# A change to a kernel

A Trainium2 kernel in raw Bass. Each change is traced through the code before it is run; then its result is given, and at the end why.

## The inputs

The reference program's inputs, by name, type and shape:

~~~text
x: float32 [64, 64, 1024]
itok_B_0_15: int32 [64]
itok_B_1_14: int32 [64]
L0_cond_weights: float32 [16, 64, 64]
L0_ffn_router_w: float32 [8, 1024]
L0_ffn_router_b: float32 [8]
L0_ffn_A: float32 [8, 16, 1024]
L0_ffn_Bm: float32 [8, 1024, 16]
L1_cond_weight: float32 [16, 1024, 1024]
L1_ffn_base_w: float32 [1024, 1024]
L1_ffn_base_b: float32 [1024]
L1_ffn_A: float32 [64, 1024]
L1_ffn_B: float32 [16, 1024, 64]
L1_ffn_router_w: float32 [16, 1024]
~~~

## The kernel

This version passes the check below. Parts that the changes do not touch are left out, as marked.

~~~python
from contextlib import ExitStack
import concourse.bass as bass
from concourse import mybir
F32 = mybir.dt.float32
F32R = mybir.dt.float32r
I32 = mybir.dt.int32
ALU = mybir.AluOpType
ACT = mybir.ActivationFunctionType
AX = mybir.AxisListType
P = 128
NB, C, D = 64, 64, 1024
KC = D // P
NW = 16
E0, R0 = 8, 16
E1, R1 = 16, 64
# ... lines 16 to 18 left out
GB = 4
GR = GB * C
GT = GR // P
NG = NB // GB
XRING = 6
NS = NG // 2
GS = 2 * GT
PAIRS_MAX = (NB + NW) // 2
SLOTS = 2 * PAIRS_MAX + 16
# ... lines 28 to 31 left out
TOK = NB * C
NX = 2 * TOK // P + E1
FIRST = 8
# ... lines 35 to 39 left out
DRING = 4
FRING = 4
HRING = 8
# ... lines 43 to 49 left out
T_ALONE = T_PLAN + NW + 1
T_BATCH = T_ALONE + SLOTS // 2
T_END = T_BATCH + NB
# ... lines 53 to 60 left out
    def __init__(self, engine, sem, value=0):
        self.engine, self.sem, self.value = engine, sem, value
# ... lines 63 to 70 left out
def build(nc, xT, id0, id1, w0, p0T, rb0, b0T, w1T, baseT, q1T, bias1, out):
# ... lines 72 to 77 left out
    with ctx:
        def sem(name):
            return ctx.enter_context(nc.semaphore(name))
# ... lines 81 to 92 left out
        experts = w[:, :, :, :].rearrange("p a k d -> p (a k d)")
        ident = sb(ctx, "ident", [P, P])
        before = sb(ctx, "before", [P, P], F32R)
# ... lines 96 to 110 left out
        etab = sb(ctx, "etab", [1, NX], I32)
        with ExitStack() as s:
# ... lines 113 to 115 left out
            w0tab = sb(s, "w0tab", [P, NW * C])
            w0blk = [sb(s, f"w0blk{i}", [P, GT, P]) for i in range(2)]
            zsb = sb(s, "zsb", [P, GT, Z0])
            hw0 = sb(s, "hw0", [P, GS, E0 * R0])
# ... lines 120 to 128 left out
        with ExitStack() as s:
            held = [sb(s, f"held{i}", [P, D]) for i in range(HELD)]
            dl = [sb(s, f"dl{i}", [P, D]) for i in range(DRING)]
# ... lines 132 to 145 left out
        with ExitStack() as s:
            b0_hi = sb(s, "b0_hi", [P, D], F32R)
            b0_lo = sb(s, "b0_lo", [P, D], F32R)
            h0_hi = sb(s, "h0_hi", [P, 2 * GR], F32R)
            h0_lo = sb(s, "h0_lo", [P, 2 * GR], F32R)
# ... lines 151 to 157 left out
        with ExitStack() as s:
            lg = sb(s, "lg", [P, NT, E1])
            rt = sb(s, "rt", [P, 6, NT, E1])
            hot = sb(s, "hot", [P, NT, E1], F32R)
            hot_sum = sb(s, "hot_sum", [P, E1], F32R)
            etab_f = sb(s, "etab_f", [1, NX])
            rv = sb(s, "rv", [P, 9, NT])
            ev = sb(s, "ev", [P, 5, E1])
        with ExitStack() as s:
            hwn = [sb(s, f"hwn{i}", [P, Z2]) for i in range(HRING)]
            hwh = sb(s, "hwh", [P, 2, 2, P], F32R)
            hwl = sb(s, "hwl", [P, 2, 2, P], F32R)
        def kept_home(t):
            return held[t - FAR] if FAR <= t < FAR + HELD else nat[t % 2]
        psum = ctx.enter_context(nc.psum_tensor("psum", [P, 8 * 512], F32))
        def bank(i, n=1):
# ... lines 174 to 183 stand in the diff
        rbias_in = sem("rbias_in")
        b0_in = sem("b0_in")
        xg_first = [sem(f"xg_first{i}") for i in range(2)]
        id1_in = sem("id1_in")
        w0_in = sem("w0_in")
# ... lines 189 to 192 left out
        iota_done = sem("iota_done")
        ident_done = sem("ident_done")
        index_chain = sem("index_chain")
        gate_chain = sem("gate_chain")
# ... lines 197 to 202 stand in the diff
        blk_zero = sem("blk_zero")
        blk_ready = sem("blk_ready")
        z_done = sem("z_done")
        z_copied = sem("z_copied")
# ... lines 207 to 211 left out
        h0_hi_done = sem("h0_hi_done")
        h0_lo_done = sem("h0_lo_done")
        o_done = sem("o_done")
# ... lines 215 to 256 left out
        hwn_in = [sem(f"hwn_in{i}") for i in range(HRING)]
        hwT_done = sem("hwT_done")
        hwh_done = sem("hwh_done")
        hwl_done = sem("hwl_done")
        x_done = sem("x_done")
        dl_dve = sem("dl_dve")
        dl_act = sem("dl_act")
        dl_out = [sem(f"dl_out{i}") for i in range(DRING)]
# ... lines 265 to 293 left out
        m_f = idx[0:NB, 352:352 + SLOTS]
        r_f = idx[0:NW, 448:448 + NW + 1]
        g_f = idx[0:NW, 480:480 + NW + 2]
        rows_f = idx[0:1, 512:512 + T_END]
# ... lines 298 to 323 left out
        fill_ps = bank(6)[0:1, 320:320 + SLOTS]
        home_ps = bank(6)[0:NB, 416:416 + NW + 2]
        batch_ps = bank(6)[0:1, 440:440 + NB]
        block = ctx.enter_context(nc.Block())
        def w_used(e):
            return e.value_load(table[0:1, T_USED:T_USED + 1], min_val=1, max_val=NW)
        def start_of(e, u):
            return e.value_load(table[0:1, bass.ds(T_START + u, 1)], min_val=0, max_val=PAIRS_MAX)
        def xp_of(j, total, ks, b=slice(0, 2)):
            return xp[:, bass.ds(slot_of(j, total), 1), b, ks, :].rearrange("p a b i c -> p (a b) i c")
        def alone(e, j):
            return e.value_load(table[0:1, bass.ds(T_ALONE + j, 1)], min_val=0, max_val=1)
        def slot_of(j, total):
            return (j + total) % 2
        def yps_of(j, total, h):
            return psum[:, bass.ds((slot_of(j, total) * 2 + 3 + h) * 512, 512)]
        def plan_of(e, u):
            w = e.value_load(table[0:1, bass.ds(T_PLAN + u, 1)], min_val=0, max_val=(1 << 14) - 1)
# ... lines 342 to 345 left out
        def _(sp):
            def load_x(g, slot):
                sp.dma_start(xg[slot][:, :, :], xT[bass.ds(g, 1), :, :, :].rearrange("g p i r -> p (g i) r")
                             ).then_inc(xg_in[slot], 16)
            for q in range(2):
# ... lines 351 to 356 stand in the diff
                load_x(g, g)
            sp.dma_start(q1raw[:, :, :], q1T).then_inc(const_in, 16)
            sp.dma_start(bias[:, :], bias1).then_inc(const_in, 16)
            for g in range(4, XRING):
                load_x(g, g)
            def store_x(g):
                sp.wait_ge(x1_added, 4 * g + 4)
                sp.dma_start(x1s[g * GB:(g + 1) * GB, :, :].rearrange("b p (i c) -> p b i c", c=C),
                             x1g[g % 2][:, :, :, :]).then_inc(x1_out[g % 2], 16)
            for g in range(NG):
                store_x(g)
                if g + XRING < NG:
                    load_x(g + XRING, g % XRING)
            for s in range(2):
                sp.wait_ge(x1_out[s], 16 + 16 * (NG // 2))
            sp.wait_ge(table_ready, 1)
            used = w_used(sp)
            total = start_of(sp, used)
            def load_pair(j):
                for h in range(2):
                    b = sp.value_load(table[0:1, bass.ds(T_LOAD + 2 * j + h, 1)], min_val=0, max_val=2 * NB + SLOTS - 1)
                    sp.dma_start(xp[:, bass.ds(slot_of(j, total), 1), h, :, :].rearrange("p a i c -> p (a i) c"),
                                 acts[bass.ds(b, 1), :, :].rearrange("b p (i c) -> p (b i) c", c=C)
                                 ).then_inc(xp_in, 16)
            def store_pair(j):
# ... lines 382 to 388 left out
                for h in range(2):
                    sp.dma_start(rhs[bass.ds(home[h], 1), :, :].rearrange("b c z -> (b c) z"),
                                 rhl[h * C:(h + 1) * C, :]).then_inc(rh_out, 16)
# ... lines 392 to 397 left out
            sp.dma_start(rawb[:, 1, :], baseT[0, :, HALF:D]).then_inc(rawb_in, 16)
# ... lines 399 to 441 left out
            for s in range(NX):
                sp.wait_ge(dl_dve, s + 1)
                sp.wait_ge(dl_act, s + 1)
                sp.dma_start(dls[s * P:(s + 1) * P, :], dl[s % DRING][:, :]).then_inc(dl_out[s % DRING], 16)
# ... lines 446 to 449 left out
            sp.wait_ge(x_done, 2 * NX)
# ... lines 451 to 499 left out
        def _(pool):
# ... lines 501 to 513 left out
            pool.memset(ident[:, :], 0.0).then_inc(ident_done, 1)
# ... lines 515 to 524 left out
            pool.wait_ge(w0_in, 16 * 3)
            def w0_block(g, slot):
                for m in range(GT):
                    for h in range(2):
                        a = pool.value_load(ids0[0:1, bass.ds(g * GB + m * 2 + h, 1)], min_val=0, max_val=NW - 1)
                        last = pool.tensor_copy(w0blk[slot][h * C:(h + 1) * C, m, h * C:(h + 1) * C],
                                                w0tab[h * C:(h + 1) * C, bass.ds(a * C, C)])
                        last.then_inc(blk_ready, 1)
# ... lines 533 to 540 left out
            pool.wait_ge(table_ready, 1)
# ... lines 542 to 551 left out
            pool.wait_ge(const_split, 2)
            pool.wait_ge(x1_added, 4 * (2 * XRING))
            for h in range(2):
# ... lines 555 to 557 left out
                pool.dma_start(xp[:, bass.ds(slot_of(0, total), 1), h, :, :].rearrange("p a i c -> p (a i) c"),
                               x1s[bass.ds(b, 1), :, :].rearrange("b p (i c) -> p (b i) c", c=C)).then_inc(xp_first, 16)
            for s in range(2):
                pool.wait_ge(x1_out[s], 16 + 16 * (NG // 2))
# ... lines 562 to 568 left out
            for s in range(NX):
                if s >= HRING:
                    pool.wait_ge(hwT_done, (s - HRING) // 2 + 1)
                pool.indirect_dma_start(
                    hwn[s % HRING][:, :], None, rhs[0:NB, :, :].rearrange("b c z -> (b c) z"),
                    bass.IndirectOffsetOnAxis(ap=rows[:, s:s + 1], axis=0)).then_inc(hwn_in[s % HRING], 16)
            for a in range(DRING):
                pool.wait_ge(dl_out[a], 16 * ((NX + DRING - 1 - a) // DRING))
            for f in range(NT):
# ... lines 578 to 580 left out
                for k, g in enumerate((ga, gb)):
                    pool.indirect_dma_start(
                        g[f % FRING][:, :], None, dls[:, :],
                        bass.IndirectOffsetOnAxis(ap=slots[:, k * NT + t:k * NT + t + 1], axis=0)
                    ).then_inc(g_in[f % FRING], 16)
        @block.scalar
        def _(act):
            act.dma_start(id_i, id1.rearrange("(b a) -> b a", a=1)).then_inc(id1_in, 16)
# ... lines 589 to 597 stand in the diff
            def z_copy(g):
                act.wait_ge(z_done, g + 1)
                act.activation(zsb[:, :, :], z_ps, ACT.Copy).then_inc(z_copied, 1)
            def two_groups(n):
# ... lines 602 to 622 stand in the diff
                    act.wait_ge(xp_first, 32)
                else:
                    act.wait_ge(xp_in, 32 * j)
                act.activation(xp_hi[:, ks, :].rearrange("p i (b c) -> p b i c", b=2), xp_of(j, total, ks),
                               ACT.Copy).then_inc(xp_hi_done, 1)
            def y_copy(j, alone):
                act.wait_ge(yT_done, 2 * j + 2)
                if alone:
                    for h in range(2):
                        last = act.activation(yp[0:C, h * 512:(h + 1) * 512], yps_of(j, total, h)[C:P, :], ACT.Copy)
                    last.then_inc(yp_act, 1)
                else:
                    act.activation(yp[:, 0:512], yps_of(j, total, 0), ACT.Copy).then_inc(yp_act, 1)
            def y_turned(v):
                for half in range(2):
                    ks = slice(half * KC // 2, (half + 1) * KC // 2)
# ... lines 639 to 641 left out
                    act.activation(yq_hi[:, ks, :], bank(half).rearrange("p (i r) -> p i r", r=P), ACT.Copy
# ... lines 643 to 650 left out
            def base_high(j):
                with act.If(j < PARTS):
# ... lines 653 to 656 left out
                    act.activation(part, home, ACT.Copy).then_inc(base_hi_done, 1)
            def rh_part(v):
                act.wait_ge(rh_done, v + 2)
                act.wait_ge(rhl_ready, 2 * v + 1)
                act.activation(rht[:, :], rh_ps[:, Z1:2 * Z1], ACT.Copy).then_inc(rht_ready, 1)
            def step(j, lone, u_next=None):
                def w_chunks(chunks):
                    if u_next is not None:
                        for i in chunks:
                            act.wait_ge(mm_done, KC * j + i + 1)
                            act.wait_ge(raw_in[i], 16 * u_next + 16)
                            act.activation(w_hi[:, i, :], raw[:, i, :], ACT.Copy).then_inc(w_hi_done, 1)
# ... lines 669 to 683 left out
            act.wait_ge(table_ready, 1)
            act.wait_ge(const_split, 2)
# ... lines 686 to 689 left out
            for s in range(2):
                act.wait_ge(x1_out[s], 16 + 16 * (NG // 2))
# ... lines 692 to 699 left out
            def y_high(t, q):
# ... lines 701 to 706 left out
                ks = slice(2 * q, 2 * q + 2)
                act.activation(xp_hi[:, ks, :].rearrange("p i (b c) -> p b i c", b=2), xp[:, t % 2, :, ks, :], ACT.Copy
                               ).then_inc(yh_done, 1)
            def keep(t):
# ... lines 711 to 714 left out
                for h in range(2):
                    act.activation(home[:, h * 512:(h + 1) * 512], bank(3 + 2 * (t % 2) + h), ACT.Copy
                                   ).then_inc(kept_done, 1)
            def expert_high(i):
                act.wait_ge(raw_in[i], used * 16 + 16)
                for h in range(2):
                    ps, e = slice(h * R1, (h + 1) * R1), 2 * i + h
                    act.activation(experts[ps, e * D:(e + 1) * D], raw[ps, i, :], ACT.Copy).then_inc(exp_hi_done, 1)
            def hw_high(m):
# ... lines 724 to 730 stand in the diff
            expert_high(1)
            for q in range(4):
                y_high(1, q)
                expert_high(2 + q)
            act.wait_ge(yT_out, total * 32 + 64)
            keep(0)
            expert_high(6)
# ... lines 738 to 743 stand in the diff
                    act.wait_ge(shift1, 1)
# ... lines 745 to 756 stand in the diff
                    if n % 4 == 3:
                        y_high(t + 1, n // 4)
                    if n == 15:
                        keep(t)
            def x1_biased(f):
                act.wait_ge(x1t_in[f % FRING], 32 * (f // FRING) + 32)
                x = x1t[f % FRING]
                for i in range(KC):
                    last = act.activation(x[:, :, i, :], x[:, :, i, :], ACT.Identity, bias=bias[:, i:i + 1])
                last.then_inc(x1b_done, 1)
# ... lines 767 to 777 left out
        def _(dve):
# ... lines 779 to 798 left out
            def index_2():
# ... lines 800 to 815 left out
                link(ts(pos_f, pos_f, 2.0, -1.0, ALU.mult, ALU.add))
# ... lines 817 to 821 left out
                link(ts(part16_f, part_f[0:NW, :], float(NW), None, ALU.subtract))
                ts(g_f, iota_f[0:NW, 0:NW + 2], pos_f, None, ALU.is_gt).then_inc(idx_dve, 1)
            def index_3():
# ... lines 825 to 829 left out
                link(tt(home_f, home_f, q_f, ALU.add))
# ... lines 831 to 833 left out
                link(dve.scalar_tensor_tensor(out=slot_f, in0=first_f, scalar=2.0, in1=q_f,
                                              op0=ALU.mult, op1=ALU.add))
                link(ts(later_f, q_f, 0.0, None, ALU.is_gt))
# ... lines 837 to 845 stand in the diff
                    link(dve.scalar_tensor_tensor(out=plan, in0=more, scalar=64.0, in1=value,
                                                  op0=ALU.mult, op1=ALU.add))
                link(ts(last_f, iota_f[0:1, 1:NW + 2], rows_f[:, T_USED:T_PLAN], 8192.0, ALU.is_equal, ALU.mult))
# ... lines 849 to 859 stand in the diff
                link(ts(slot_iota, slot_iota, float(NB), None, ALU.add))
                link(tt(slot_iota, slot_iota, m_f[0:1, :], ALU.mult))
                link(tt(rows_f[:, T_LOAD:T_STORE], rows_f[:, T_LOAD:T_STORE], slot_iota, ALU.add))
                dve.tensor_copy(table[0:1, :], rows_f).then_inc(table_ready, 1)
            def second_layer_constants():
                link(ts(desc1[:, :], iota_f[:, 0:E1], -1.0, float(E1), ALU.mult, ALU.add))
                link(dve.tensor_copy(iota[:, :], iota_i))
                link(ts(tok[:, :], iota_f[:, 0:NT], float(P), part_f, ALU.mult, ALU.add))
                link(ts(tok[:, :], tok[:, :], 1.0, None, ALU.add))
# ... lines 869 to 871 left out
                tt(q2[:, :, Z1:2 * Z1], q1raw[:, :, :], q2[:, :, 0:Z1].bitcast(F32), ALU.subtract
                   ).then_inc(const_split, 1)
            def gates(link, n, desc, shift_sem, exp_sem, turn, eps):
# ... lines 875 to 878 left out
                tt(sh, lg, bcast(mx, 2, n), ALU.subtract).then_inc(shift_sem, 1)
# ... lines 880 to 889 left out
                link(tt(oh2, oh1, oh2, ALU.add))
# ... lines 891 to 893 left out
                if eps:
                    link(dve.reduce_sum(zz, e, AX.X))
                    link(dve.scalar_tensor_tensor(out=s, in0=zz, scalar=eps, in1=s, op0=ALU.mult, op1=ALU.add))
# ... lines 897 to 900 left out
            def gates0(n):
                ln = Chain(dve, gate_chain, n * CH0)
                dve.wait_ge(yz_done, 2 * n + 2)
                for k in range(2):
                    ln(tt(sm[:, 2, k * GT:(k + 1) * GT, 0:E0], yz_ps[k][:, :, 0:E0], bcast(rbias[:, :], 1, GT), ALU.add))
                w = gates(ln, E0, desc0, shift0, exp0, n + 1, None)
                assert ln.value == (n + 1) * CH0
                for m in range(GS):
# ... lines 909 to 917 stand in the diff
                    dve.wait_ge(x1_out[g % 2], (g - g % 2) * 8 + 16)
                for q in (2 * part, 2 * part + 1):
                    dve.wait_ge(o_done, 4 * g + q + 1)
                    ks = slice(2 * q, 2 * q + 2)
                    tt(x1g[g % 2][:, :, ks, :].rearrange("p b i c -> p i b c"),
                       bank(3 + q).rearrange("p (i b c) -> p i b c", i=2, b=GB),
                       x[:, ks, :].rearrange("p i (b c) -> p i b c", b=GB), ALU.add).then_inc(x1_added, 1)
            def w_low(n, i):
                dve.wait_ge(w_hi_done, n * KC + i + 1)
                tt(w_lo[:, i, :], raw[:, i, :], w_hi[:, i, :].bitcast(F32), ALU.subtract).then_inc(w_lo_done, 1)
            index_0()
            for m in range(GS):
                link(ts(desc0[:, m, :], iota_f[:, 0:E0], -1.0, float(E0), ALU.mult, ALU.add))
# ... lines 931 to 956 stand in the diff
                with dve.If(one > 0):
                    dve.wait_ge(xp_hi_done, 2 * j + half + 1)
                    tt(xp_hi[:, ks, C:P], xp_of(j, total, ks, slice(0, 1)).rearrange("p b i c -> p (b i) c"),
                       xp_hi[:, ks, 0:C].bitcast(F32),
                       ALU.subtract).then_inc(xp_lo_done, 1)
                with dve.Else():
                    dve.wait_ge(xp_hi_done, 2 * j + half + 1)
                    tt(xp_lo[:, ks, :].rearrange("p i (b c) -> p b i c", b=2), xp_of(j, total, ks),
                       xp_hi[:, ks, :].bitcast(F32).rearrange("p i (b c) -> p b i c", b=2), ALU.subtract
                       ).then_inc(xp_lo_done, 1)
            def y_copy(j, alone):
                if alone:
                    dve.wait_ge(yp_act, j + 2)
                    for h in range(2):
                        hs = slice(h * 512, (h + 1) * 512)
                        last = tt(yp[0:C, hs], yps_of(j, total, h)[0:C, :], yp[0:C, hs], ALU.add)
                    last.then_inc(yp_dve, 1)
# ... lines 974 to 977 left out
            def y_turned(v, half):
                ks = slice(half * KC // 2, (half + 1) * KC // 2)
                dve.wait_ge(yq_hi_done, 2 * v + half + 1)
                tt(yq_lo[:, ks, :], bank(half).rearrange("p (i r) -> p i r", r=P), yq_hi[:, ks, :].bitcast(F32),
                   ALU.subtract).then_inc(yq_lo_done, 1)
            def base_low(j):
                with dve.If(j < PARTS):
# ... lines 985 to 989 left out
                    tt(low, home, high.bitcast(F32), ALU.subtract).then_inc(base_lo_done, 1)
            def rh_sum(v):
                dve.wait_ge(rht_ready, v + 1)
                dve.wait_ge(rh_out, 32 * v + 32)
                tt(rhl[:, 0:2 * R1].rearrange("p (a r) -> p a r", a=2), bcast(rh_ps[:, 0:R1], 1, 2),
                   bcast(rht[:, 0:R1], 1, 2), ALU.add).then_inc(rhl_ready, 1)
                tt(rhl[:, 2 * R1:Z2], rh_ps[:, R1:Z1], rht[:, R1:Z1], ALU.add).then_inc(rhl_ready, 1)
# ... lines 997 to 1016 left out
            dve.wait_ge(table_ready, 1)
# ... lines 1018 to 1022 left out
            for s in range(2):
                dve.wait_ge(x1_out[s], 16 + 16 * (NG // 2))
# ... lines 1025 to 1039 left out
            def expert_low(i):
                for h in range(2):
                    ps, other, e = slice(h * R1, (h + 1) * R1), slice((1 - h) * R1, (2 - h) * R1), 2 * i + h
                    dve.wait_ge(exp_hi_done, e + 1)
                    tt(experts[other, e * D:(e + 1) * D], raw[ps, i, :], experts[ps, e * D:(e + 1) * D].bitcast(F32),
                       ALU.subtract).then_inc(exp_lo_done, 1)
            rl = Chain(dve, route_chain)
# ... lines 1047 to 1051 left out
            def choose_first():
                dve.wait_ge(lg_in, 16)
                rl(dve.reduce_max(mx, lg[:, :, :], AX.X))
                tt(sh, lg[:, :, :], bcast(mx, 2, E1), ALU.subtract).then_inc(shift1, 1)
# ... lines 1056 to 1100 left out
            def tile_of_rows():
                rl(tt(hot_a[:, :, :], bcast(iota[:, 0:NX], 1, 2 * NT), bcast(place_f[:, 0, :], 2, NX), ALU.is_equal))
                for k in range(2):
                    ks = slice(k * NT, (k + 1) * NT)
                    tt(hot_a[:, ks, :], hot_a[:, ks, :].bitcast(F32), bcast(tok[:, :], 2, NX), ALU.mult
# ... lines 1106 to 1111 left out
            def slot_rows():
                spread = rt[:, 2, 0:NX // E1, :].rearrange("p t e -> p (t e)")
                dve.wait_ge(hot_b_used, 8)
                found = bank(7)[:, 0:NX]
                rl(ts(spread, found, 0.0, tok[:, 0:1], ALU.is_equal, ALU.mult))
                dve.scalar_tensor_tensor(out=rows[:, :], in0=found, scalar=-1.0, in1=spread, op0=ALU.add, op1=ALU.add
                                         ).then_inc(rows_done, 1)
            def expert_past(h):
                n = NX // 2
                past = rt[0:1, 0:2, :, :].rearrange("p a t e -> p (a t e)")[:, 0:n * E1].rearrange(
                    "p (s e) -> p s e", e=E1)
                if h == 0:
                    rl(tt(upto, off, tiles, ALU.add))
# ... lines 1125 to 1135 stand in the diff
            expert_low(1)
            for q in range(4):
                y_low(1, q)
                expert_low(2 + q)
# ... lines 1140 to 1162 left out
                if n in (3, 5):
                    expert_past((n - 3) // 2)
                if n % 2 == 1:
                    y_low(7, n // 2)
# ... lines 1167 to 1179 stand in the diff
                    if n % 4 == 3:
                        y_low(t + 1, n // 4)
            def add_experts(f):
                t = ORDER[f]
                a = f % FRING
                dve.wait_ge(g_in[a], 32 * (f // FRING) + 32)
                if t < KEPT:
# ... lines 1187 to 1194 left out
                    dve.scalar_tensor_tensor(out=fin[a][:, :], in0=ga[a][:, :], scalar=g1[:, t:t + 1], in1=base,
                                             op0=ALU.mult, op1=ALU.add).then_inc(n1_done, 1)
                    dve.wait_ge(n1_done, sum(i < KEPT for i in ORDER[:f + 1]))
                elif t == NT - 1:
                    dve.wait_ge(ft_done, 2 * (f - FRING) + 2)
                    for h in range(2):
# ... lines 1201 to 1206 left out
                        dve.scalar_tensor_tensor(out=fin[a][:, hs], in0=gb[a][:, hs], scalar=g2[:, t:t + 1],
                                                 in1=fin[a][:, hs], op0=ALU.mult, op1=ALU.add).then_inc(n2_done, 1)
# ... lines 1209 to 1219 left out
                dve.scalar_tensor_tensor(out=fin[a][:, :], in0=gb[a][:, :], scalar=g2[:, t:t + 1], in1=fin[a][:, :],
                                         op0=ALU.mult, op1=ALU.add).then_inc(n2_done, 1)
            def finish(f):
                dve.wait_ge(x1b_done, f + 1)
                for h in range(2):
# ... lines 1225 to 1227 left out
                    tt(x, turned(f, h).rearrange("p (i b c) -> p i b c", b=2, c=C), x, ALU.add).then_inc(out_ready, 1)
# ... lines 1229 to 1241 left out
        def _(pe):
            mm = pe.matmul
            def index_sums(n):
                pe.wait_ge(idx_dve, n)
                if n == 1:
                    last = mm(prefix_ps, before_f, hot_f, start=True, stop=True)
                elif n == 2:
                    mm(npb_ps, ones_f, hot_even_f, start=True, stop=True)
                    mm(npc_ps, hot_f, even_f, start=True, stop=True)
                    last = mm(nseq_ps, hot_f, ones_f[:, 0:1], start=True, stop=True)
                elif n == 3:
                    mm(pos_ps, hotT_f, pos_f, start=True, stop=True)
                    mm(start_ps, npw_f, g_f, start=True, stop=True)
                    mm(odd_ps, hotT_f, odd_f, start=True, stop=True)
                    last = mm(home_ps, nsw_f, g_f, start=True, stop=True)
                else:
                    mm(rows_ps[:, T_LOAD:T_STORE], part_f[0:NB, :], m_f, start=True, stop=True)
                    mm(rows_ps[:, T_STORE:T_ADAPTER], home_f, m_f, start=True, stop=True)
                    mm(rows_ps[:, T_ADAPTER:T_START], part16_f, r_f, start=True, stop=True)
                    mm(rows_ps[:, T_START:T_ODD], np_f, g_f, start=True, stop=True)
                    mm(rows_ps[:, T_ODD:T_USED], odd_f, r_f, start=True, stop=True)
                    mm(rows_ps[:, T_USED:T_PLAN], used_f, ones_f[0:NW, 0:1], start=True, stop=True)
                    mm(fill_ps, ones_f[:, 0:1], m_f, start=True, stop=True)
                    last = mm(batch_ps, part_f[0:NB, :], home_hot_f, start=True, stop=True)
                last.then_inc(idx_pe, 1)
# ... lines 1267 to 1270 left out
            def z_of(g, m):
                slot = g % XRING
                if m == 0:
                    pe.wait_ge(xg_in[slot], g // XRING * 16 + (16 if slot else 0))
                    pe.wait_ge(z_copied, g)
                for i in range(KC):
                    last = mm(z_ps[:, m, :], xg[slot][:, i, m * P:(m + 1) * P], p0[:, i, :],
                              start=i == 0, stop=i == KC - 1)
                if m == GT - 1:
                    last.then_inc(z_done, 1)
            def first_z(q):
                pe.wait_ge(p0_in[q], 16)
                pe.wait_ge(xg_first[q], 16)
                for i in range(q * KC // 2, (q + 1) * KC // 2):
                    for m in range(GT):
                        last = mm(z_ps[:, m, :], xg[0][:, i, m * P:(m + 1) * P], p0[:, i, :],
                                  start=i == 0 and m == 0, stop=i == KC - 1, skip_group_check=True)
                if q == 1:
                    last.then_inc(z_done, 1)
            def y_of(g):
                pe.wait_ge(z_copied, g + 1)
                pe.wait_ge(blk_ready, 4 * g + 4)
                if g >= 2:
                    pe.wait_ge(hw0_ready, GS * (g // 2))
                for m in range(GT):
# ... lines 1296 to 1333 stand in the diff
            first_z(1)
# ... lines 1335 to 1344 stand in the diff
            pe.wait_ge(table_ready, 1)
            def turn(v):
                pe.wait_ge(yp_act, v + 1)
# ... lines 1348 to 1350 left out
                for i in range(KC):
                    last = pe.transpose(psum[:, i * P:(i + 1) * P], yp[:, i * P:(i + 1) * P], ident[:, :])
                    if i % (KC // 2) == KC // 2 - 1:
                        last.then_inc(yT_done, 1)
            def rh_of(v):
                pe.wait_ge(yq_lo_done, 2 * v + 3)
                pe.wait_ge(rhl_ready, 2 * v + 1)
                for i in range(KC):
                    mm(rh_ps, yq_hi[:, i, :], q2[:, i, :], start=i == 0, stop=False, skip_group_check=True)
                    last = mm(rh_ps[:, 0:Z1], yq_lo[:, i, :], q2[:, i, 0:Z1], start=False, stop=i == KC - 1,
                              skip_group_check=True)
                last.then_inc(rh_done, 1)
            def y_of_pair(j, n_w, two):
                for i in range(KC):
# ... lines 1365 to 1367 left out
                    for h in range(2):
                        hs = slice(h * 512, (h + 1) * 512)
                        yps = yps_of(j, total, h)
                        if two:
                            last = split_product(yps, xp_hi[:, i, :], xp_lo[:, i, :],
                                                 w_hi[:, i, hs], w_lo[:, i, hs], i == 0, i == KC - 1)
                        else:
                            mm(yps, xp_hi[:, i, :], w_hi[:, i, hs], start=i == 0, stop=False,
                               skip_group_check=True)
                            last = mm(yps, xp_hi[:, i, :], w_lo[:, i, hs], start=False, stop=i == KC - 1,
                                      skip_group_check=True)
                    last.then_inc(mm_done, 1)
# ... lines 1380 to 1383 left out
            pe.wait_ge(const_split, 2)
# ... lines 1385 to 1394 left out
            def base_part(t, n):
# ... lines 1396 to 1406 left out
                hs = slice(h * 512, (h + 1) * 512)
                last = split_product(bank(3 + 2 * (t % 2) + h), xp_hi[:, k, :], xp_lo[:, k, :],
                                     base_hi[:, k, hs], base_lo[:, k, hs], k == 0, k == KC - 1)
                if n % 4 == 3:
                    last.then_inc(y_used, 1)
            def rank_sums():
                pe.wait_ge(hot_ready, 1)
                mm(bank(0), before[:, :], hot[:, :, :].rearrange("p t e -> p (t e)"), start=True, stop=False,
                   skip_group_check=True)
                for t in range(NT - 1):
                    mm(bank(0)[:, (t + 1) * E1:NT * E1].rearrange("p (t e) -> p t e", e=E1), ones[:, :],
                       bcast(hot[:, t, :], 1, NT - 1 - t), start=False, stop=t == NT - 2, skip_group_check=True)
                mm(bank(1)[:, 0:E1], ones[:, :], hot_sum[:, :], start=True, stop=True).then_inc(sums_done, 1)
            def row_sums(n):
# ... lines 1421 to 1423 left out
                for i in range(8):
                    kt = 8 * n + i
                    last = mm(bank(7)[:, 0:NX], hot_b[n % 2][:, i, :], hot_a[:, kt, :], start=kt == 0,
# ... lines 1427 to 1449 stand in the diff
                if f >= 2 and part.start == 0:
                    pe.wait_ge(out_ready, 2 * f - 2)
                for i in range(KC)[part]:
                    last = pe.transpose(turned(f, i // 4)[:, (i % 4) * P:(i % 4 + 1) * P],
                                        fin[f % FRING][:, i * P:(i + 1) * P], ident[:, :])
                    if i % 4 == 3:
                        last.then_inc(ft_done, 1)
            for t in range(FIRST):
                for n in range(16):
                    base_part(t, n)
                    if t == 0 and n == 1:
                        turn(total)
                    if t == 0 and n == 5:
# ... lines 1463 to 1478 stand in the diff
                    turn_hw(s // 2 + 1)
            f = 0
            for i in range(LAST):
                now = finishes(i)
                for n in range(16):
# ... lines 1484 to 1486 left out
                    if i == LAST - 1 and n == 14:
                        turn_out(NT - 1, slice(0, KC // 2))
                f += len(now)
            turn_out(f, slice(KC // 2, KC))
def kernel(**inputs):
# ... lines 1492 to 1496 left out
    experts_b = a["L1_ffn_B"].transpose(0, 2, 1).reshape(1, E1 * R1, D)
# ... lines 1498 to 1513 left out
    for name, array in arrays.items():
        array = np.ascontiguousarray(array)
        feeds[name] = array
        args.append(nc.dram_tensor(name, array.shape, mybir.dt.from_np(array.dtype), kind="ExternalInput").ap())
# ... lines 1518 to 1521 left out
~~~

## The check

Each version is built for the chip and then run in the instruction-level simulator with its race detector on. The run must end, and the outputs must be finite and agree with the reference within bounds. A version can fail by a data race, a semaphore race, a deadlock, NaN or inf, wrong values, a read of memory that it has not written, or a refusal by the build. The simulator fills memory that was never written with NaN and refuses most reads of bytes that still belong to an earlier tile. The race detector takes semaphore waits and drains, with what follows from them, as order. Queue order serves between TensorE's matmuls and transposes, except in the row-tile case below; on another engine it does not order a compute instruction's write after an earlier compute instruction's read, whatever the distance. It also counts as data races, when nothing orders them, two engines on one PSUM bank and 32-partition quadrant, reads included; two matmuls from different row tiles of one tiling mode into one bank and quadrant; and two Pool instructions in which different Q7 cores both read or both write the same 16 partitions, the cores being counted from each operand's start partition. A wait on an engine's compute instruction covers its earlier compute instructions. Most reads of SBUF or PSUM bytes last written under another tensor's name are refused, padding included.

## Change 1, to the kernel above

~~~diff
--- before.py
+++ after.py
@@ -174,10 +174,12 @@
             return psum[:, i * 512:(i + n) * 512]
         z_ps = bank(0)[:, 0:GT * Z0].rearrange("p (m z) -> p m z", m=GT)
         yz_ps = [bank(b)[:, 0:GT * Z0].rearrange("p (m z) -> p m z", m=GT) for b in (1, 7)]
-        h0T_ps = bank(2)
+        def h0T_of(g):
+            return bank(1)[:, 0:GR] if g == NG - 1 else bank(2)[:, g % 2 * GR:(g % 2 + 1) * GR]
         rh_ps = bank(2)[:, 0:2 * Z1]
-        def hwT_ps(m):
-            return bank(2 + m % 2 * 5)[:, 0:2 * P].rearrange("p (a r) -> p a r", a=2)
+        hwT_ps = bank(7)[:, 0:2 * P].rearrange("p (a r) -> p a r", a=2)
+        def delta_ps(s, h):
+            return bank((2 * s + h) % 3)
         def turned(f, h):
             return bank((0, 1, 2, 7)[f % 2 * 2 + h])
         const_in = sem("const_in")
@@ -197,6 +199,7 @@
         p0_in = [sem(f"p0_in{i}") for i in range(2)]
         idx_dve = sem("idx_dve")
         idx_pe = sem("idx_pe")
+        idx_read = sem("idx_read")
         table_ready = sem("table_ready")
         const_split_hi = sem("const_split_hi")
         const_split = sem("const_split")
@@ -351,6 +354,8 @@
                 ks = slice(q * KC // 2, (q + 1) * KC // 2)
                 sp.dma_start(p0[:, ks, :], p0T[:, ks, :]).then_inc(p0_in[q], 16)
                 sp.dma_start(xg[0][:, ks, :], xT[0, :, ks, :]).then_inc(xg_first[q], 16)
+            for h in range(2):
+                sp.dma_start(w0tab[h * C:(h + 1) * C, :], w0).then_inc(w0_in, 16)
             load_x(1, 1)
             sp.dma_start(b0raw[:, :], b0T).then_inc(b0_in, 16)
             for g in range(2, 4):
@@ -589,9 +594,6 @@
             act.dma_start(id_row_i, id1.partition_broadcast(NW)).then_inc(id1_in, 16)
             act.dma_start(ids0[0:1, :], id0.rearrange("(a b) -> a b", a=1)).then_inc(w0_in, 16)
             act.dma_start(rbias[:, :], rb0.partition_broadcast(P)).then_inc(rbias_in, 16)
-            act.wait_ge(xg_first[0], 16)
-            for h in range(2):
-                act.dma_start(w0tab[h * C:(h + 1) * C, :], w0).then_inc(w0_in, 16)
             def w_high(i, n_in):
                 act.wait_ge(raw_in[i], n_in)
                 act.activation(w_hi[:, i, :], raw[:, i, :], ACT.Copy).then_inc(w_hi_done, 1)
@@ -602,21 +604,27 @@
                 act.wait_ge(shift0, n + 1)
                 act.activation(sm[:, 1, :, :], sm[:, 0, :, :], ACT.Exp).then_inc(exp0, 1)
                 act.wait_ge(h0T_done, n + 1)
-                act.activation(h0_hi[:, :], h0T_ps, ACT.Copy).then_inc(h0_hi_done, 1)
-                if n < NS - 1:
-                    for k in range(2):
-                        z_copy(2 * n + 2 + k)
-                        if NS - 5 <= n:
-                            w_high(2 * (n - NS + 5) + k, 16)
+                for k in range(2):
+                    g = 2 * n + k
+                    if n > 0:
+                        act.wait_ge(o_done, 4 * (g - 2) + 4)
+                    rows_of_g = slice(k * GR, (k + 1) * GR)
+                    act.activation(h0_hi[:, rows_of_g], h0T_of(g), ACT.Copy).then_inc(h0_hi_done, 1)
             z_copy(0)
-            z_copy(1)
             act.wait_ge(b0_in, 16)
             act.activation(b0_hi[:, :], b0raw[:, :], ACT.Copy).then_inc(const_split_hi, 1)
+            z_copy(1)
+            z_copy(2)
             for n in range(NS):
                 two_groups(n)
                 if n == 0:
                     act.wait_ge(const_in, 16 * 2)
                     act.activation(q2[:, :, 0:Z1], q1raw[:, :, :], ACT.Copy).then_inc(const_split_hi, 1)
+                for k in range(2):
+                    if 2 * n + 3 + k < NG:
+                        z_copy(2 * n + 3 + k)
+                    if n < NS - 1 and NS - 5 <= n:
+                        w_high(2 * (n - NS + 5) + k, 16)
             def x_high(j, half):
                 ks = slice(half * KC // 2, (half + 1) * KC // 2)
                 if isinstance(j, int):
@@ -724,7 +732,7 @@
                 act.wait_ge(hwT_done, m + 1)
                 if m >= 2:
                     act.wait_ge(x_done, 4 * m - 4)
-                act.activation(hwh[:, m % 2, :, :], hwT_ps(m), ACT.Copy).then_inc(hwh_done, 1)
+                act.activation(hwh[:, m % 2, :, :], hwT_ps, ACT.Copy).then_inc(hwh_done, 1)
             act.wait_ge(mm_done, total * KC)
             expert_high(0)
             rh_part(total)
@@ -738,6 +746,8 @@
             expert_high(7)
             for t in range(2, FIRST + 1):
                 for q in range(4):
+                    if t == FIRST and q == 3:
+                        hw_high(0)
                     y_high(t, q)
                 keep(t - 1)
                 if t == 3:
@@ -745,12 +755,11 @@
                     act.activation(rt[:, 1, :, :], rt[:, 0, :, :], ACT.Exp).then_inc(exp1, 1)
                     act.wait_ge(shift2, 1)
                     act.activation(rv[:, 4, :], rv[:, 2, :], ACT.Exp).then_inc(exp1, 1)
-            hw_high(0)
             for s in range(NX):
                 act.wait_ge(x_done, 2 * s + 2)
                 if s >= DRING:
                     act.wait_ge(dl_out[s % DRING], 16 * (s // DRING))
-                act.activation(dl[s % DRING][:, 512:1024], bank(1), ACT.Copy).then_inc(dl_act, 1)
+                act.activation(dl[s % DRING][:, 512:1024], delta_ps(s, 1), ACT.Copy).then_inc(dl_act, 1)
                 if s % 2 == 0 and s + 2 < NX:
                     hw_high(s // 2 + 1)
                 for t, n in mixed(s):
@@ -837,9 +846,13 @@
                 link(tt(later_f, odd_ps, later_f, ALU.mult))
                 link(tt(slot_f, slot_f, later_f, ALU.add))
                 ts(m_f, iota_f[0:NB, 0:SLOTS], slot_f, None, ALU.is_equal).then_inc(idx_dve, 1)
-            def index_4():
+            def index_read():
                 dve.wait_ge(idx_pe, 4)
                 link(dve.tensor_copy(rows_f[:, 0:T_PLAN], rows_ps))
+                link(ts(m_f[0:1, :], fill_ps, -1.0, 1.0, ALU.mult, ALU.add))
+                dve.tensor_copy(rows_f[:, T_BATCH:T_END], batch_ps).then_inc(idx_read, 1)
+            def index_4():
+                dve.wait_ge(idx_read, 1)
                 plan = rows_f[:, T_PLAN:T_ALONE]
                 for more, value in ((rows_f[:, T_ODD:T_USED], rows_f[:, T_START + 1:T_ODD]),
                                     (plan, rows_f[:, T_START:T_ODD - 1])):
@@ -849,11 +862,9 @@
                 link(tt(plan, plan, last_f, ALU.add))
                 link(ts(rows_f[:, T_ADAPTER:T_START], rows_f[:, T_ADAPTER:T_START], float(NW), None, ALU.add))
                 link(ts(slot_iota, iota_f[0:1, 0:SLOTS], float(NB), None, ALU.add))
-                link(ts(m_f[0:1, :], fill_ps, -1.0, 1.0, ALU.mult, ALU.add))
                 link(tt(slot_iota, slot_iota, m_f[0:1, :], ALU.mult))
                 link(tt(rows_f[:, T_STORE:T_ADAPTER], rows_f[:, T_STORE:T_ADAPTER], slot_iota, ALU.add))
                 link(tt(rows_f[:, T_ALONE:T_BATCH], m_f[0:1, 1:SLOTS:2], m_f[0:1, 0:SLOTS:2], ALU.subtract))
-                link(dve.tensor_copy(rows_f[:, T_BATCH:T_END], batch_ps))
                 link(ts(total_f, rows_f[:, T_ODD - 1:T_ODD], 2.0, None, ALU.mult))
                 link(ts(slot_iota, iota_f[0:1, 0:SLOTS], total_f, None, ALU.subtract))
                 link(ts(m_f[0:1, :], slot_iota, 0.0, None, ALU.is_ge))
@@ -909,9 +920,11 @@
                     tt(hw0[:, m, :].rearrange("p (e r) -> p e r", e=E0),
                        yz_ps[m // GT][:, m % GT, E0:Z0].rearrange("p (e r) -> p e r", e=E0),
                        bcast(w[:, m, :], 2, R0), ALU.mult).then_inc(hw0_ready, 1)
-            def hidden_low(n):
-                dve.wait_ge(h0_hi_done, n + 1)
-                tt(h0_lo[:, :], h0T_ps, h0_hi[:, :].bitcast(F32), ALU.subtract).then_inc(h0_lo_done, 1)
+            def hidden_low(g):
+                rows_of_g = slice(g % 2 * GR, (g % 2 + 1) * GR)
+                dve.wait_ge(h0_hi_done, g + 1 if g >= NG - 2 else g - g % 2 + 2)
+                tt(h0_lo[:, rows_of_g], h0T_of(g), h0_hi[:, rows_of_g].bitcast(F32), ALU.subtract
+                   ).then_inc(h0_lo_done, 1)
             def add_x(g, part):
                 x = xg[g % XRING]
                 if part == 0:
@@ -931,26 +944,40 @@
             index_1()
             index_2()
             index_3()
-            index_4()
+            index_read()
             dve.wait_ge(rbias_in, 16)
             gates0(0)
             dve.wait_ge(const_split_hi, 1)
             tt(b0_lo[:, :], b0raw[:, :], b0_hi[:, :].bitcast(F32), ALU.subtract).then_inc(const_split, 1)
-            for n in range(NS):
-                hidden_low(n)
-                if n > 0:
+            for n in range(NS - 1):
+                hidden_low(2 * n)
+                hidden_low(2 * n + 1)
+                if n == 0:
+                    index_4()
+                else:
                     add_x(2 * n - 1, 1)
+                if n == NS - 2:
+                    gates0(n + 1)
                 add_x(2 * n, 0)
                 add_x(2 * n, 1)
                 if n == 1:
                     dve.wait_ge(const_split_hi, 2)
                     second_layer_constants()
-                for i in (2 * (n - NS + 5) - 1, 2 * (n - NS + 5)):
-                    if 0 <= i < KC:
-                        w_low(0, i)
-                if n < NS - 1:
+                if n < NS - 2:
                     gates0(n + 1)
-                add_x(2 * n + 1, 0)
+                    add_x(2 * n + 1, 0)
+                if NS - 5 <= n < NS - 2:
+                    w_low(0, 2 * (n - NS + 5))
+                    w_low(0, 2 * (n - NS + 5) + 1)
+            hidden_low(NG - 2)
+            add_x(NG - 3, 0)
+            add_x(NG - 3, 1)
+            hidden_low(NG - 1)
+            w_low(0, KC - 2)
+            add_x(NG - 2, 0)
+            add_x(NG - 2, 1)
+            w_low(0, KC - 1)
+            add_x(NG - 1, 0)
             add_x(NG - 1, 1)
             def x_low(j, half, one):
                 ks = slice(half * KC // 2, (half + 1) * KC // 2)
@@ -1125,11 +1152,11 @@
                 rl(tt(past, bcast(upto[0:1, :], 1, n), bcast(iota[0:1, h * n:(h + 1) * n], 2, E1), ALU.is_le))
                 rl(dve.reduce_sum(etab_f[:, h * n:(h + 1) * n], past, AX.X))
             def expert_table():
-                rl(ts(etab_f[:, :], etab_f[:, :], float(E1 - 1), None, ALU.min))
+                rl(ts(etab_f[:, :], etab_f[:, :], float(E1 - 1), float(D), ALU.min, ALU.mult))
                 dve.tensor_copy(etab[:, :], etab_f[:, :]).then_inc(etab_ready, 1)
             def hw_low(m):
                 dve.wait_ge(hwh_done, m + 1)
-                tt(hwl[:, m % 2, :, :], hwT_ps(m), hwh[:, m % 2, :, :].bitcast(F32), ALU.subtract
+                tt(hwl[:, m % 2, :, :], hwT_ps, hwh[:, m % 2, :, :].bitcast(F32), ALU.subtract
                    ).then_inc(hwl_done, 1)
             expert_low(0)
             rh_sum(total)
@@ -1167,13 +1194,14 @@
             slot_rows()
             expert_table()
             for q in range(4):
+                if q == 3:
+                    hw_low(0)
                 y_low(8, q)
-            hw_low(0)
             for s in range(NX):
                 dve.wait_ge(x_done, 2 * s + 1)
                 if s >= DRING:
                     dve.wait_ge(dl_out[s % DRING], 16 * (s // DRING))
-                dve.tensor_copy(dl[s % DRING][:, 0:512], bank(0)).then_inc(dl_dve, 1)
+                dve.tensor_copy(dl[s % DRING][:, 0:512], delta_ps(s, 0)).then_inc(dl_dve, 1)
                 if s % 2 == 0 and s + 2 < NX:
                     hw_low(s // 2 + 1)
                 for t, n in mixed(s):
@@ -1296,38 +1324,42 @@
                     last = mm(yz_ps[g % 2][:, m, :], w0blk[g % 2][:, m, :], zsb[:, m, :], start=True, stop=True)
                 last.then_inc(yz_done, 1)
             def expand(g):
+                pe.wait_ge(h0_lo_done, g + 1)
                 for q in range(4):
                     if g > 0:
                         pe.wait_ge(x1_added, 4 * g + q - 3)
                     elif q == 3:
-                        pe.wait_ge(table_ready, 1)
+                        pe.wait_ge(idx_read, 1)
                     for i in (2 * q, 2 * q + 1):
                         o = bank(3 + q)[:, (i % 2) * GR:(i % 2 + 1) * GR]
                         hs = slice(g % 2 * GR, (g % 2 + 1) * GR)
                         last = split_product(o, b0_hi[:, i * P:(i + 1) * P], b0_lo[:, i * P:(i + 1) * P],
                                              h0_hi[:, hs], h0_lo[:, hs], i % 2 == 0, i % 2 == 1)
                     last.then_inc(o_done, 1)
-                    if q == 0 and g + 2 < NG:
-                        y_of(g + 2)
-            def two_groups(n):
+            def turn_h0(n):
                 pe.wait_ge(hw0_ready, GS * (n + 1))
                 if n > 0:
-                    pe.wait_ge(h0_lo_done, n)
+                    pe.wait_ge(h0_lo_done, 2 * n)
                 for m in range(GS):
-                    last = pe.transpose(h0T_ps[:, m * P:(m + 1) * P], hw0[:, m, :], ident[:, :])
+                    last = pe.transpose(h0T_of(2 * n + m // GT)[:, m % GT * P:(m % GT + 1) * P], hw0[:, m, :],
+                                        ident[:, :])
                 last.then_inc(h0T_done, 1)
+            def two_groups(n):
                 if n < NS - 1:
-                    z_of(2 * n + 2, 1)
-                if n == 0:
-                    pe.wait_ge(const_split, 1)
-                pe.wait_ge(h0_lo_done, n + 1)
+                    turn_h0(n)
+                    z_of(2 * n + 3, 0)
+                    y_of(2 * n + 2)
+                    z_of(2 * n + 3, 1)
+                    if n == 0:
+                        pe.wait_ge(const_split, 1)
+                    y_of(2 * n + 3)
                 expand(2 * n)
-                if n < NS - 1:
-                    z_of(2 * n + 3, 0)
-                    z_of(2 * n + 3, 1)
+                if n == NS - 2:
+                    turn_h0(n + 1)
                 expand(2 * n + 1)
                 if n < NS - 2:
                     z_of(2 * n + 4, 0)
+                    z_of(2 * n + 4, 1)
             index_sums(1)
             index_sums(2)
             first_z(0)
@@ -1335,10 +1367,11 @@
             index_sums(3)
             z_of(1, 0)
             y_of(0)
+            index_sums(4)
             z_of(1, 1)
-            index_sums(4)
             y_of(1)
             z_of(2, 0)
+            z_of(2, 1)
             pe.wait_ge(ident_done, 2)
             for n in range(NS):
                 two_groups(n)
@@ -1427,23 +1460,25 @@
                               stop=kt == 2 * NT - 1, skip_group_check=True)
                 last.then_inc(hot_b_used, 1)
             def turn_hw(m):
-                if m >= 2:
-                    pe.wait_ge(hwl_done, m - 1)
+                if m >= 1:
+                    pe.wait_ge(hwl_done, m)
                 for a in range(2):
                     s = 2 * m + a
                     pe.wait_ge(hwn_in[s % HRING], 16 * (s // HRING) + 16)
-                    last = pe.transpose(hwT_ps(m)[:, a, :], hwn[s % HRING][:, 0:2 * R1], ident[:, :])
+                    last = pe.transpose(hwT_ps[:, a, :], hwn[s % HRING][:, 0:2 * R1], ident[:, :])
                 last.then_inc(hwT_done, 1)
             def expert_of(s):
-                return pe.value_load(etab[0:1, s:s + 1], min_val=0, max_val=E1 - 1)
+                return nc.values_load(etab[0:1, s:s + 1], engines=[mybir.EngineType.PE], min_val=0,
+                                      max_val=(E1 - 1) * D,
+                                      skip_runtime_bounds_check_because="VectorE bounds every entry to 15 * D")
             def expert(s, e):
                 pe.wait_ge(hwl_done, s // 2 + 1)
                 for h in range(2):
-                    if s > 0:
-                        pe.wait_ge(dl_act if h else dl_dve, s)
-                    m = experts[:, bass.ds(e * D + h * 512, 512)]
-                    mm(bank(h), hwh[:, s // 2 % 2, s % 2, :], m, start=True, stop=False, skip_group_check=True)
-                    mm(bank(h), hwl[:, s // 2 % 2, s % 2, :], m, start=False, stop=True, skip_group_check=True
+                    if 2 * s + h >= 3:
+                        pe.wait_ge(dl_dve if h else dl_act, s - 1 + h)
+                    m = experts[:, bass.ds(e + h * 512, 512)]
+                    mm(delta_ps(s, h), hwh[:, s // 2 % 2, s % 2, :], m, start=True, stop=False, skip_group_check=True)
+                    mm(delta_ps(s, h), hwl[:, s // 2 % 2, s % 2, :], m, start=False, stop=True, skip_group_check=True
                        ).then_inc(x_done, 1)
             def turn_out(f, part=slice(0, KC)):
                 pe.wait_ge(n2_done, f + 1 + (part.start > 0))
@@ -1463,16 +1498,17 @@
                         rh_of(total)
                     if t == FIRST - 2 and n % 2 == 1:
                         row_sums(n // 2)
+                    if t == FIRST - 1 and n == 13:
+                        turn_hw(0)
                 if t == 2:
                     rank_sums()
             pe.wait_ge(etab_ready, 1)
             pe.wait_ge(exp_lo_done, E1)
-            turn_hw(0)
-            e = expert_of(0)
+            ahead = [expert_of(0), expert_of(1)]
             for s in range(NX):
-                expert(s, e)
-                if s + 1 < NX:
-                    e = expert_of(s + 1)
+                expert(s, ahead.pop(0))
+                if s + 2 < NX:
+                    ahead.append(expert_of(s + 2))
                 for t, n in mixed(s):
                     base_part(t, n)
                 if s % 2 == 0 and s + 2 < NX:
~~~

### Trace

1. Hunks in diff order.
- PSUM views: `h0T_of(g)` (bank 2 halves, bank 1 for g = 15), `hwT_ps` fixed in bank 7, `delta_ps(s, h)` in banks 0 to 2.
- New semaphore `idx_read`.
- SP now loads `w0tab` on `w0_in`; ACT drops those DMAs and its `xg_first[0]` wait.
- ACT `two_groups`: per-group `h0_hi` copies, new `o_done` wait; `z_copy` runs one group further ahead.
- ACT `hw_high` reads `hwT_ps`; `hw_high(0)` moves earlier; the `dl` copy reads `delta_ps(s, 1)`.
- DVE `index_read` split from `index_4` (`rows_ps`, `fill_ps`, `batch_ps`).
- DVE `hidden_low(g)` per group; main loop reordered, tail peeled.
- `etab` scaled by D; `hw_low` reads `hwT_ps`; `hw_low(0)` earlier; the `dl` copy reads `delta_ps(s, 0)`.
- PE `expand`, `turn_h0`, `two_groups` and prologue reordered.
- PE `turn_hw`, `expert_of`, `expert` with new waits; `turn_hw(0)` earlier; `ahead` list.

Constants: GR = 256, GT = 2, NG = 16, NS = 8, GS = 4, NX = 80.

2. `w0_in`. Increments remain three of 16 (`ids0`, two `w0tab`), and Pool waits `16 * 3`, the full count. No partial value is waited on in the printed lines.

3. Bank 6. PE `expand(0)` at q = 3 waits `idx_read` 1, attached to the last of the three DVE reads, which covers the earlier two. `index_4` waits `idx_read` 1 before reading `rows_f`. The `link(ts(m_f[0:1, :], fill_ps...` write follows `idx_pe` 4, so PE has finished reading `m_f`. `table_ready` now comes at n = 0 after `hidden_low(1)`; PE's own wait for it stands after its loop, and `y_of(4)`, whose blocks Pool fills behind it, comes only in `two_groups(1)`, so no cycle forms.

4. Bank 0 and `zsb`. `z_of(g, 0)` waits `z_copied` g, so ACT has read `z_ps`. Is ACT's write of `zsb` in `z_copy(g)` after PE's read in `y_of(g-1)`? PE order for n = 0: `z_of(3,0)`, `y_of(2)`, `z_of(3,1)` (increments `z_done` to 4), `y_of(3)`, expands, `z_of(4,0)`, `z_of(4,1)`. `z_copy(3)` waits `z_done` 4, issued after `y_of(2)`; `z_copy(4)` waits 5, after `y_of(3)`. Prologue: `y_of(1)` precedes `z_of(2,1)`. A wait on a PE instruction covers its earlier ones, which settles it.

5. Deadlock in the main loop? n = 0: `y_of(2)` needs `z_copied` 3, done before the ACT loop. `y_of(3)` needs `z_copy(3)`, after ACT `two_groups(0)`, which needs `h0T_done` 1, already issued. `expand(0)` needs `h0_lo_done` 1. ACT then waits `z_done` 5, after `expand(1)`, which needs `x1_added` 1 to 4 from `add_x(0, ·)`; those need only `o_done`. `gates0(1)` follows and needs ACT's Exp in `two_groups(1)`, reached after `z_copy(4)`. No cycle.
n = 6: DVE runs `add_x(11,1)`, `gates0(7)`, `add_x(12,·)`. `gates0(7)` needs `yz_done` 16 (`y_of(15)`, needing `z_copy(15)`) and the Exp of `two_groups(7)`. ACT after `two_groups(6)`: `z_copy(15)`, `w_high(6)`, `w_high(7)`, Exp. `w_high` waits only on `raw_in`. `expand(12)` needs `x1_added` 45 to 48, from `add_x(11,·)`, done. `turn_h0(7)` needs `hw0_ready` 32 and `h0_lo_done` 14, both given. `expand(13)` needs `add_x(12)`, next on DVE. ACT g = 14 needs `o_done` 52, g = 15 needs 56 (`expand(13)`, which needs nothing that ACT issues after its Exp). The tail resolves in order.

6. Bank 2 in the main loop. `turn_h0(n)` waits `h0_lo_done` 2n, covering both DVE reads of the previous pair, which followed ACT's. For g < 14 `hidden_low` waits `g - g % 2 + 2`, so both ACT reads of bank 2 finish before DVE reads. For g = 14 DVE waits 15 and reads bank 2 while ACT reads bank 1 for g = 15: different banks. g = 15 waits 16.

7. Bank 1 as `h0T_of(15)`. It is also `yz_ps[0]`, read by `gates0(7)`; `turn_h0(7)` waits `hw0_ready` 32, the last such read. No `y_of` follows. `y_of(2n+2)` rewrites `yz_ps` after `hw0_ready` `GS * (g // 2)`, and `y_of(2n+3)` likewise: 4 for g = 2 and 3.

8. `h0_hi`, `h0_lo`, `hw0`. ACT overwrites half k after `o_done` 4(g-2)+4, the end of `expand(g-2)`. DVE's read of that half in `hidden_low(g-2)` precedes `expand(g-2)` through `h0_lo_done`. DVE's write of `h0_lo` follows through `h0_hi_done`. `gates0(n+1)` rewrites `hw0` after `hidden_low(2n)`, which follows `h0T_done` n+1. For n = 6, `hw0` is read by `turn_h0(7)` only after `gates0(7)`. All ordered.

9. Tail bank use against later phases. The first later PE write of banks 0 and 1 is `turn(v)`, and of bank 2 `rh_of`; both come after `expand(15)`, which waits `h0_lo_done` 16.

10. `hwT_ps` in bank 7 with `turn_hw(0)` moved to t = 7, n = 13. Bank 7 columns 0:80 hold `found`, written by `row_sums` at t = 6 and read twice by DVE in `slot_rows`. Previously `turn_hw(0)` followed `etab_ready`; now it precedes it. Its waits: `hwn_in[0]` 16 and `hwn_in[1]` 16. Those gathers take offsets from `rows`, written by the last read of `found`, which increments `rows_done`. Pool's wait stands in lines 562 to 568, left out; the gather itself is unchanged and consumes that instruction's output, so the data dependence carries the order. For m ≥ 1 `hwl_done` m covers DVE's read, which followed ACT's via `hwh_done`.

11. Deadlock from that move? PE blocks at t = 7, n = 13 until `rows`. On DVE `slot_rows` follows the loop containing `y_low(7, ·)` and needs `hot_b_used` 8, issued at t = 6. It precedes `y_low(8, ·)`. ACT `hw_high(0)` sits before `y_high(8, 3)`; `base_part(7, 14)` and `(7, 15)` use tile 7 data only. `y_high(8, 0..2)` waits are left out; `y_used` increments at n = 3, 7, 11 precede n = 13.

12. `delta_ps` rotation. s = 0: banks 0, 1. s = 1: 2, 0. s = 2: 1, 2. s = 79: 158 % 3 = 2, 0. Index i = 2s+h reuses the bank of i-3. For h = 0 that is (s-2, 1), read by ACT, count s-1: the wait is `dl_act`, s-1. For h = 1 it is (s-1, 0), read by DVE, count s: the wait is `dl_dve`, s. Both match. Readers wait `x_done` 2s+1 and 2s+2 on their own bank; concurrent PE writes target the other banks. First writes: banks 0, 1 as before; bank 2 was last read as `rh_ps` by `rh_sum(total)`, earlier on DVE than `etab_ready`. After the loop, `turned` uses 0, 1, 2, 7 after `n2_done`, which follows all `dl_out`.

13. `hwh`/`hwl` slot m % 2: `x_done` 4m-4 covers pair m-2; `hw_low` follows by `hwh_done`.

14. `etab`. min(…, 15)·1024 ≤ 15360, exact in fp32; `bass.ds(e + h * 512, 512)` ends at 16384 = E1·D. Whether `nc.values_load` returns a single value and accepts these arguments, the Trainium skill does not say. Two values are live at once; the loads follow the `etab_ready` wait.

15. Weighing. No printed line gives a race, cycle or wrong index. The riskiest new access is `turn_hw(0)` into bank 7 over `found`, closed by `pe.wait_ge(hwn_in[s % HRING], ...)` through the gather's dependence on `rows`. The remaining exposure is the builder's handling of `values_load` and omitted waits. The version is expected to pass.

Verdict before the run: it passes the check (chance of passing: 66 in 100).

### Result

The version passed the check. It also gave the right result on a Trainium2 chip.

## Why change 1 passed

A near version failed with a data race:

~~~text
PsumBankConflict: PSUM bank conflict (core 0): DVE READ(psum) and the earlier Activation READ(psum) both use PSUM bank 2, partitions 0-31, and nothing orders them: the earlier instruction is Activation instruction #11 and engine DVE is only synchronized with Activation instructions through #10.
Prior Instruction I-4588 : ACT Activation out=[dt.float32r@h0_hi_set+256:[[512, 128], [1, 256]]] in=[dt.float32@psum_set+1280:[[4096, 128], [1, 256]], 0, 1, 0] func=ActivationFunctionType.Copy  update:S[h0_hi_done]++1
[cut]
~~~

From that version to this one:

~~~diff
--- before.py
+++ after.py
@@ -175,5 +175,6 @@
         z_ps = bank(0)[:, 0:GT * Z0].rearrange("p (m z) -> p m z", m=GT)
         yz_ps = [bank(b)[:, 0:GT * Z0].rearrange("p (m z) -> p m z", m=GT) for b in (1, 7)]
-        h0T_ps = bank(2)
+        def h0T_of(g):
+            return bank(1)[:, 0:GR] if g == NG - 1 else bank(2)[:, g % 2 * GR:(g % 2 + 1) * GR]
         rh_ps = bank(2)[:, 0:2 * Z1]
         hwT_ps = bank(7)[:, 0:2 * P].rearrange("p (a r) -> p a r", a=2)
@@ -609,5 +610,5 @@
                         act.wait_ge(o_done, 4 * (g - 2) + 4)
                     rows_of_g = slice(k * GR, (k + 1) * GR)
-                    act.activation(h0_hi[:, rows_of_g], h0T_ps[:, rows_of_g], ACT.Copy).then_inc(h0_hi_done, 1)
+                    act.activation(h0_hi[:, rows_of_g], h0T_of(g), ACT.Copy).then_inc(h0_hi_done, 1)
             z_copy(0)
             act.wait_ge(b0_in, 16)
@@ -922,6 +923,6 @@
             def hidden_low(g):
                 rows_of_g = slice(g % 2 * GR, (g % 2 + 1) * GR)
-                dve.wait_ge(h0_hi_done, g + 1)
-                tt(h0_lo[:, rows_of_g], h0T_ps[:, rows_of_g], h0_hi[:, rows_of_g].bitcast(F32), ALU.subtract
+                dve.wait_ge(h0_hi_done, g + 1 if g >= NG - 2 else g - g % 2 + 2)
+                tt(h0_lo[:, rows_of_g], h0T_of(g), h0_hi[:, rows_of_g].bitcast(F32), ALU.subtract
                    ).then_inc(h0_lo_done, 1)
             def add_x(g, part):
@@ -1341,5 +1342,6 @@
                     pe.wait_ge(h0_lo_done, 2 * n)
                 for m in range(GS):
-                    last = pe.transpose(h0T_ps[:, m * P:(m + 1) * P], hw0[:, m, :], ident[:, :])
+                    last = pe.transpose(h0T_of(2 * n + m // GT)[:, m % GT * P:(m % GT + 1) * P], hw0[:, m, :],
+                                        ident[:, :])
                 last.then_inc(h0T_done, 1)
             def two_groups(n):
~~~

The exposed place is PSUM bank 2, whose two 256-column halves ACT and DVE both read. The check counts two engines on one bank and quadrant as a race, reads included. The Trainium skill, "PSUM — Partial Sum Buffer", states the same for trn2: a ScalarE read beside a VectorE read collides even on disjoint columns.

In the near version `hidden_low` waited `dve.wait_ge(h0_hi_done, g + 1)`. For an even g that covers only ACT's copy of the first half. The message names ACT's copy of the second half: `psum_set+1280` is 2·512 + 256, written to `h0_hi_set+256`. It is Activation #11, and DVE is synchronized only through #10. The DVE instruction is cut from the message, but the count fixes it: ACT's four DMAs, three `z_copy` calls, the `b0_hi` copy and the Exp make nine, so #10 and #11 are the copies of groups 0 and 1, and the DVE read of bank 2 that follows only #10 is `hidden_low(0)`, which waited for 1.

This version waits `g + 1 if g >= NG - 2 else g - g % 2 + 2`. Groups 0 and 1 both wait for 2, and groups 12 and 13 for 14, so ACT has left bank 2 first. Group 14 waits only for 15, which holds because `h0T_of(15)` is `bank(1)[:, 0:GR]`. That bank is free, since `turn_h0(7)` waits `hw0_ready` 32, after the reads of `yz_ps[0]` in `gates0(7)`. The near version on a chip: not run.

The trace in hindsight. Step 6 decided it, with step 7 for bank 1.

Step 5 is false at "those need only `o_done`": `add_x(0, 0)` also waits `x1_out[0]` 16, from an increment that is not printed. Step 7 is false at "`hw0_ready` 32, the last such read": `yz_ps[0]` is last read at m = 1, count 30, which 32 covers.

Step 10 rested on left-out Pool lines and a guess; in raw Bass a data dependence orders nothing without a wait. Step 11 rested on left-out waits in `y_high` and `base_part`. The pass settles both for the check, and settles step 14's doubt: `nc.values_load` builds and runs.

To carry over. When one ACT copy out of a PSUM bank is split into per-half copies with a DVE read behind each, check that the DVE wait counts ACT's last read of that bank and quadrant, not only of its own columns. A smaller count is safe only where the other half sits in another bank or quadrant, or where something else, such as a wait of ACT on DVE's read, orders ACT's later read and DVE's.
